# A change to a kernel

A Trainium2 kernel in raw Bass. Each change is traced through the code before it is run; then its result is given, and at the end why.

## The inputs

The reference program's inputs, by name, type and shape:

~~~text
x: float32 [8, 256, 128]
ctx_1024: float32 [8, 256, 128]
g_xattn: float32 [4]
g_ffn: float32 [4]
L0_xattn_igate_kernel: float32 [384, 4]
L0_xattn_igate_bias: float32 [4]
L0_xattn_fgate_kernel: float32 [384, 4]
L0_xattn_fgate_bias: float32 [4]
L0_xattn_rms_scale: float32 [32]
L0_ffn_router_w: float32 [128, 8]
L0_ffn_w1: float32 [8, 128, 512]
L0_ffn_b1: float32 [8, 512]
L0_ffn_w2: float32 [8, 512, 128]
L0_ffn_b2: float32 [8, 128]
L0_ffn_gamma: float32 [8, 128]
L0_ffn_beta: float32 [8, 128]
L1_xattn_Wq: float32 [128, 128]
L1_xattn_Wk: float32 [128, 128]
L1_xattn_Wv: float32 [128, 128]
L1_ffn_router_w: float32 [32, 128]
L1_ffn_router_bias: float32 [32]
L1_ffn_gate_w: float32 [32, 128, 128]
L1_ffn_up_w: float32 [32, 128, 128]
L1_ffn_down_w: float32 [32, 128, 128]
L1_ffn_sgate_w: float32 [512, 128]
L1_ffn_sup_w: float32 [512, 128]
L1_ffn_sdown_w: float32 [128, 512]
L2_xattn_Wq: float32 [128, 128]
L2_xattn_Wkv: float32 [16, 128]
L2_xattn_Wc: float32 [128, 128]
L2_ffn_q_w: float32 [128, 128]
L2_ffn_q_b: float32 [128]
L2_ffn_k_w: float32 [128, 64]
L2_ffn_k_b: float32 [64]
L2_ffn_v_w: float32 [128, 64]
L2_ffn_v_b: float32 [64]
L2_ffn_o_w: float32 [128, 128]
L2_ffn_o_b: float32 [128]
L2_ffn_router_w: float32 [128, 8]
L2_ffn_router_b: float32 [8]
L2_ffn_w1: float32 [8, 128, 256]
L2_ffn_b1: float32 [8, 256]
L2_ffn_w2: float32 [8, 256, 128]
L2_ffn_b2: float32 [8, 128]
L3_xattn_Wq: float32 [128, 128]
L3_xattn_bq: float32 [128]
L3_xattn_Wk: float32 [128, 128]
L3_xattn_bk: float32 [128]
L3_xattn_Wv: float32 [128, 128]
L3_xattn_bv: float32 [128]
L3_ffn_gate_w: float32 [8, 128]
L3_ffn_lb_bias: float32 [8]
L3_ffn_w1: float32 [8, 128, 128]
L3_ffn_w2: float32 [8, 128, 128]
L3_ffn_cfc: float32 [128, 128]
L3_ffn_cproj: float32 [128, 128]
~~~

## The kernel

This version passes the check below. Parts that the changes do not touch are left out, as marked.

~~~python
from contextlib import ExitStack
import numpy as np
import concourse.bass as bass
from concourse import mybir
F32 = mybir.dt.float32
F16 = mybir.dt.float16
BF16 = mybir.dt.bfloat16
U32 = mybir.dt.uint32
ALU = mybir.AluOpType
ACT = mybir.ActivationFunctionType
X_AXIS = mybir.AxisListType.X
P = 128
B, S, D = 8, 256, 128
N = B * S
T = N // P
CH = 512
NC_ = N // CH
TC = CH // P
# ... lines 19 to 24 stand in the diff
    def __init__(self, sem):
        self.sem, self.n = sem, 0
    def inc(self, ins):
        ins.then_inc(self.sem, 1)
        self.n = self.n + 1
    def link(self, eng, ins):
        self.inc(ins)
# ... lines 32 to 38 stand in the diff
        if loads is not None:
# ... lines 40 to 45 stand in the diff
            for t in range(T):
                st.inc(nc.vector.bn_stats(k.stats[:, t, :], k.x[:, t, :]))
            dve.wait_ge(st.sem, st.n)
            for t in range(T):
                st.inc(nc.vector.bn_aggr(k.mv[:, t, :], k.stats[:, t, :]))
            dve.wait_ge(st.sem, st.n)
            nc.vector.tensor_scalar(k.std[:, :], k.mv[:, :, 1], LN_EPS, None, ALU.add).then_inc(k.ln_var, 1)
            dve.wait_ge(k.ln_std, c0 + 1)
            st.link(dve, nc.vector.reciprocal(k.rstd[:, :], k.std[:, :]))
            for t in range(T):
                nc.vector.tensor_scalar(k.xn[:, t, :], k.x[:, t, :], k.mv[:, t, 0:1], k.rstd[:, t:t + 1],
                                        ALU.subtract, ALU.mult).then_inc(k.ln_xn, 1)
        @block.tensor
        def _(pe):
            for t in range(T):
                pe.wait_ge(k.ln_xn, c0 * T + t + 1)
                nc.tensor.transpose(k.ps[:, t // TC, (t % TC) * P:(t % TC + 1) * P], k.xn[:, t, :],
                                    k.ident[:, :]).then_inc(k.ln_tp, 1)
        @block.scalar
        def _(act):
            act.wait_ge(k.ln_var, c0 + 1)
            nc.scalar.activation(k.std[:, :], k.std[:, :], ACT.Sqrt).then_inc(k.ln_std, 1)
            for c in range(NC_):
                act.wait_ge(k.ln_tp, c0 * T + TC * (c + 1))
                nc.scalar.activation(k.xnT[:, c * CH:(c + 1) * CH], k.ps[:, c, :], ACT.Copy)
def setup(nc, k):
    loads = [(k.attn[:, :, :], k.d["ctx"].rearrange("(t p) d -> p t d", p=P)),
             (k.ident[:, :], k.d["ident"]), (k.gates_raw[:, :], k.d["g_all"]),
             (k.misc[:, 0:S + P], k.d["cmask"]),
             (k.x[:, :, :], k.d["x"].rearrange("(t p) d -> p t d", p=P))]
    with nc.Block() as block:
        @block.sync
        def _(sp):
            for dst, src in loads:
                sp.dma_start(dst, src).then_inc(k.setup_in, 16)
        @block.tensor
        def _(pe):
            pe.wait_ge(k.setup_in, 16 * len(loads))
            for t in range(T):
                nc.tensor.transpose(k.ps[:, t // TC, (t % TC) * P:(t % TC + 1) * P], k.attn[:, t, :],
                                    k.ident[:, :]).then_inc(k.ctx_tp, 1)
        @block.scalar
        def _(act):
            act.wait_ge(k.setup_in, 16 * len(loads))
            nc.scalar.activation(k.tanh_g[:, :], k.gates_raw[:, :], ACT.Tanh)
            for c in range(NC_):
                act.wait_ge(k.ctx_tp, TC * (c + 1))
                nc.scalar.activation(k.ctxT[:, c * CH:(c + 1) * CH], k.ps[:, c, :], ACT.Copy)
        @block.gpsimd
        def _(pool):
            nc.gpsimd.memset(k.sel[:, :], 0.0).then_inc(k.sel_zero, 1)
            nc.gpsimd.memset(k.NM[:, :, :, :], 0.0)
            nc.gpsimd.memset(k.keys[:, :], 0.0)
            nc.gpsimd.memset(k.misc[:, 6 * S:7 * S], 0.0)
        @block.vector
        def _(dve):
            dve.wait_ge(k.setup_in, 16 * len(loads))
            nc.vector.tensor_copy(k.cmask[:, :], k.misc[:, 0:S + P])
            nc.vector.tensor_copy(k.identb[:, :], k.ident[:, :])
def load_first(k, sp):
    loads = [(k.w[n][:], k.d[n]) for n in k.w if n.startswith("l0")] + [(k.identh[:, :], k.d["identh"])]
    k.first_n = 16 * (len(loads) + 1)
    for dst, src in loads:
        sp.dma_start(dst, src).then_inc(k.first_in, 16)
    sp.wait_ge(k.sel_zero, 1)
    sp.dma_start(k.sel32[:, :], k.d["sel32"]).then_inc(k.first_in, 16)
def load_rest(k, sp):
    loads = [(k.consts[:, :], k.d["consts"]), (k.iota[:, :], k.d["iota"])]
    loads += [(k.w[n][:], k.d[n]) for n in k.w if not n.startswith("l0")]
    k.rest_n = 16 * len(loads)
    for dst, src in loads:
        sp.dma_start(dst, src).then_inc(k.rest_in, 16)
# ... lines 118 to 120 left out
        def _(pe):
            pe.wait_ge(loaded, count)
        @block.scalar
        def _(act):
            act.wait_ge(loaded, count)
        @block.gpsimd
        def _(pool):
            pool.wait_ge(loaded, count)
        @block.vector
        def _(dve):
            dve.wait_ge(loaded, count)
def mlstm(nc, k):
# ... lines 133 to 135 left out
    SC = float(1.0 / np.sqrt(HD))
# ... lines 137 to 149 left out
    s_w, s_g, s_ps, s_f, s_tp, s_st, s_L, s_d, s_c, s_o, s_nrm, s_v, s_var, s_std = [
        k.sem("l0_" + n) for n in ("gate_w", "gate_mm", "gate_act", "gate_dve", "gate_tp", "scores", "logdecay",
                                   "decay", "weighted", "out", "normed", "values", "var", "std")]
    s_tt, s_keys = k.sem("l0_gate_cols"), k.sem("l0_keys")
# ... lines 154 to 165 left out
        at = k.attn[:, 2 * b:2 * b + 2, :].rearrange("p t (h e) -> p t h e", h=NH)
# ... lines 167 to 173 left out
    with nc.Block() as block:
        @block.sync
        def _(sp):
            for t in range(T):
                sp.dma_start(Vm[:, t, :, 0:HD], k.d["ctx"][t * P:(t + 1) * P, :].rearrange("p (h e) -> p h e", h=NH)
                             ).then_inc(s_v, 16)
            load_rest(k, sp)
        @block.gpsimd
        def _(pool):
            nc.gpsimd.memset(Vm[:, :, :, HD:HD + 1], 1.0).then_inc(s_v, 1)
        @block.tensor
        def _(pe):
# ... lines 186 to 194 left out
            for i, src in enumerate((a_, em)):
# ... lines 196 to 226 left out
            pe.wait_ge(s_v, 16 * T + 1)
# ... lines 228 to 233 left out
        def _(act):
            st = k.act_steps
            for h in (0, 1):
                copy_keys(h, lambda dst, src: nc.scalar.activation(dst, src, ACT.Copy))
            act.wait_ge(s_g, 1)
            st.link(act, nc.scalar.activation(f_[:, :], k.ps[R:2 * R, 6, 0:S], ACT.Identity, bias=gb[0:R, 1:2]))
            nc.scalar.activation(nf[:, :], f_[:, :], ACT.Abs).then_inc(s_ps, 1)
            act.wait_ge(s_ps, 1)
            st.link(act, nc.scalar.activation(ex[:, :], nf[:, :], ACT.Exp, scale=-1.0))
            nc.scalar.activation(cs[:, :], ex[:, :], ACT.Ln, bias=1.0).then_inc(s_ps, 1)
            act.wait_ge(s_f, 1)
            nc.scalar.activation(em[:, :], M_[:, :], ACT.Exp, scale=-1.0).then_inc(s_f, 1)
            act.wait_ge(s_tt, 1)
            for r in range(R):
                act.wait_ge(s_L, r + 1)
                if r >= 2:
                    act.wait_ge(s_c, r - 1)
                lg = k.ps[:, 2 + r % 2, :]
                nc.scalar.activation(dT[r % 2][:, 0:S], lg[:, 0:S], ACT.Exp, bias=aT[:, 0, r:r + 1])
                nc.scalar.activation(dT[r % 2][:, S:W3], lg[:, S:W3], ACT.Exp, bias=aT[:, 1, r:r + 1]).then_inc(s_d, 1)
            act.wait_ge(s_var, 1)
            nc.scalar.activation(ss, ss, ACT.Sqrt).then_inc(s_std, 1)
# ... lines 256 to 292 left out
    out, at = {}, 0
# ... lines 294 to 297 left out
class Weights:
    LIFT = 2048.0
    STAGE = 1024
    def __init__(self, k, cfg):
        self.k, self.cfg = k, cfg
# ... lines 303 to 305 left out
        half = k.big[:, self.dn:self.dn + self.up].bitcast(F16)
# ... lines 307 to 310 left out
        end = 16 * N // 2
        self.ring = [k.big[:, end - (i + 1) * self.STAGE:end - (i + 1) * self.STAGE + self.cols] for i in range(2)]
        assert self.pieces * self.experts == E and self.cols <= self.STAGE and self.dn + self.up <= end - 2 * self.STAGE
        self.s_in = [k.sem(f"{cfg['tag']}_piece_in{i}") for i in range(2)]
        self.s_hi, self.s_rest, self.s_done = [k.sem(f"{cfg['tag']}_piece_{n}") for n in ("hi", "rest", "split")]
    def load(self, sp, p):
        if p >= 2:
            sp.wait_ge(self.s_done, p - 1)
        sp.dma_start(self.ring[p % 2], self.k.d[self.cfg["tag"] + "_up"][:, p * self.cols:(p + 1) * self.cols]
# ... lines 320 to 328 left out
    def down(self, e, f):
        at = (e * self.cfg["nf"] + f) * P
        return self.k.big[:, at:at + P]
    def up_cols(self, e, f):
        at = (e * self.nub + f) * P
        return slice(at, at + P)
def load_layer(nc, k, cfg, sp):
    tag, E, per = cfg["tag"], cfg["E"], cfg["nf"] * P
    width = k.d[tag + "_aux"].shape[1]
    sp.dma_start(k.aux[:, 0:width], k.d[tag + "_aux"]).then_inc(k.aux_in, 16)
    k.aux_n += 1
    k.w_n += 1
    for p in range(2):
        cfg["weights"].load(sp, p)
    for q in range(4):
        a, b = E * q // 4 * per, E * (q + 1) // 4 * per
        sp.dma_start(k.big[:, a:b], k.d[tag + "_dn"][:, a:b]).then_inc(k.w_in[q], 16)
def route(nc, k, cfg):
# ... lines 347 to 357 left out
    one = k.small[:, 24 * T:25 * T]
    idx_i = k.idx_i[:, :].rearrange("p (t j) -> p t j", j=8)
    G = k.G[:, :, 0:E]
    gT = k.V[0:E, 0:N]
    s_mm, s_arg, s_exp, s_g, s_tp, s_ev, s_b = [k.sem(f"{tag}_r_{n}") for n in
# ... lines 363 to 365 left out
    s_xh = k.sem(f"{tag}_x_hi")
    with nc.Block() as block:
        @block.gpsimd
        def _(pool):
            weights.split(nc, pool, 0)
            pool.wait_ge(s_xh, 1)
            nc.gpsimd.tensor_tensor(k.xl, src, k.xh, ALU.subtract)
            weights.split(nc, pool, 1)
        @block.sync
        def _(sp):
            load_layer(nc, k, cfg, sp)
        @block.tensor
        def _(pe):
            pe.wait_ge(k.aux_in, 16 * k.aux_n)
            for t in range(T):
                mm = nc.tensor.matmul(k.ps[:, 7, t * E:(t + 1) * E], src[:, t * P:(t + 1) * P], a["router"],
                                      start=True, stop=True)
            mm.then_inc(s_mm, 1)
            if has_bias_rows:
                pe.wait_ge(s_g, 1)
                for t in range(T):
                    mm = nc.tensor.transpose(k.ps[0:E, t // TC, (t % TC) * P:(t % TC + 1) * P], G[:, t, :], k.ident[:, :])
                mm.then_inc(s_tp, 1)
                pe.wait_ge(s_ev, 1)
                for t in range(T):
                    mm = nc.tensor.matmul(k.ps[:, t // TC, (t % TC) * P:(t % TC + 1) * P], gT[:, t * P:(t + 1) * P],
                                          a["bias_rows"][0:E, :], start=True, stop=True)
                mm.then_inc(s_b, 1)
        @block.scalar
        def _(act):
            nc.scalar.activation(k.xh, src, ACT.Copy).then_inc(s_xh, 1)
            act.wait_ge(s_xh, 1)
            nc.scalar.activation(k.xs, k.xh, ACT.Copy, scale=1.0 / Weights.LIFT)
            act.wait_ge(s_arg, 1)
            nc.scalar.activation(w, w, ACT.Exp, scale=-1.0 if kind == "sigmoid" else 1.0).then_inc(s_exp, 1)
            if kind == "softmax_all":
                nc.scalar.activation(eq, eq, ACT.Exp).then_inc(s_exp, 1)
            if has_bias_rows:
                act.wait_ge(s_tp, 1)
                nc.scalar.activation(gT, k.ps[0:E, 0:4, :].rearrange("p a b -> p (a b)"), ACT.Copy).then_inc(s_ev, 1)
                act.wait_ge(s_b, 1)
                nc.scalar.activation(k.attn[:, :, :], k.ps[:, 0:4, :].rearrange("p a (t d) -> p (a t) d", d=D), ACT.Copy)
        @block.vector
        def _(dve):
# ... lines 410 to 424 left out
            dve.wait_ge(st.sem, st.n)
            for t in range(T):
                st.inc(nc.vector.max_index(idx_i[:, t, :], top[:, t, :], pick[:, t, :]))
            dve.wait_ge(st.sem, st.n)
# ... lines 429 to 472 left out
def moe(nc, k, cfg):
# ... lines 474 to 491 left out
    s_up, s_act, s_h, s_dn, s_cb, s_xb, s_R, s_var, s_rs, s_ch, s_ser = [k.sem(f"{tag}_{n}") for n in
# ... lines 493 to 501 left out
    with nc.Block() as block:
        @block.sync
        def _(sp):
            for p in range(2, weights.pieces):
                weights.load(sp, p)
        @block.tensor
        def _(pe):
            def chunk(c):
                for e in range(E + 1):
                    if e < E:
# ... lines 512 to 515 left out
                        for f in range(nub):
# ... lines 517 to 526 left out
                            for n, (w, x) in enumerate(terms):
# ... lines 528 to 545 left out
        def _(act):
            def chunk(c):
                for e in range(E):
                    if kind in ("swiglu", "relu2"):
                        act.wait_ge(s_up, c * (E * nub) + e * nub + 1)
                        if not (first(c) and e < R):
                            act.wait_ge(s_h, c * E + e - R + 1)
                        nc.scalar.activation(SG[e % R], k.ps[:, (e * nub) % nU, :],
                                             ACT.Silu if kind == "swiglu" else ACT.Relu).then_inc(s_act, 1)
                    else:
                        if not (first(c) and e < R):
                            act.wait_ge(s_dn, c * E + e - R + 1)
                        for f in range(nf):
                            i = e * nub + f
                            act.wait_ge(s_up, c * (E * nub) + i + 1)
                            nc.scalar.activation(H[e % R][:, f, :], k.ps[:, i % nU, :], ACT.Gelu,
                                                 bias=a["b1"][:, e * nf + f:e * nf + f + 1]).then_inc(s_act, 1)
            chunks(act, chunk)
# ... lines 564 to 673 left out
                if first(c):
                    size.append(st.n - base)
            chunks(dve, chunk)
def slot(e):
    return slice(e, e + 1)
CFG0 = dict(tag="l0f", E=8, route_E=8, K=2, nf=4, nub=4, piece=2, kind="gelu_ln", route="softmax_top", tanh=1,
            src=lambda k: k.xnT[:, :], gate_col=slot,
            aux=[("router", 8), ("b1", 32), ("gamma", 8 * D), ("b2", 8 * D), ("bias_rows", D)])
CFG1 = dict(tag="l1f", E=36, route_E=32, K=4, nf=1, nub=2, piece=4, kind="swiglu", route="softmax_all", tanh=3,
            guard=(ALU.max, 1e-12), src=lambda k: k.xnT[:, :], gate_col=slot,
            aux=[("router", 32), ("router_bias", 32)])
CFG2 = dict(tag="l2f", E=8, route_E=8, K=2, nf=2, nub=2, piece=4, kind="gelu", route="softmax_all", tanh=5,
            guard=(ALU.add, 1e-8), src=lambda k: k.xnT[:, :], gate_col=slot,
            aux=[("router", 8), ("router_bias", 8), ("b1", 16), ("bias_rows", D)])
CFG3 = dict(tag="l3f", E=9, route_E=8, K=2, nf=1, nub=1, piece=3, kind="relu2", route="sigmoid", tanh=7,
            src=lambda k: k.xnT[:, :], gate_col=slot,
            aux=[("router", 8), ("router_bias", 8)])
def ffn(cfg):
    def stage(nc, k):
        cfg["weights"] = Weights(k, cfg)
        route(nc, k, cfg)
        moe(nc, k, cfg)
    return stage
NHEAD = 16
class Split:
    def __init__(self, k, tag, n_q, n_all, bias_q, bias_k, sign_q, sign_k, dest):
        self.k, self.n, self.dest = k, n_all, dest
        self.late_ring = 4
        self.q = n_q
        self.bias, self.sign = (bias_q, bias_k), (sign_q, sign_k)
        self.s_mm, self.s_hi, self.s_out = (k.sem(f"{tag}_{n}") for n in ("proj", "split_hi", "split"))
        self.hi = k.hi
        self.v = k.misc
    def side(self, i):
        return 0 if i < self.q else 1
    ring = lambda self, i: self.late_ring if i >= self.q else 4
    def bank(self, i):
        return self.k.ps[:, i % self.ring(i), :]
    def tensor_ready(self, pe, i):
        if i >= 4:
            pe.wait_ge(self.s_out, max(i - self.ring(i) + 1, self.q if self.ring(i) < 4 else 0))
    def scalar(self, nc, act, i):
        act.wait_ge(self.s_mm, i + 1)
        if i >= 2:
            act.wait_ge(self.s_out, i - 1)
        b = self.bias[self.side(i)]
        hi = self.hi[:, i % 2, :]
        if b is None:
            nc.scalar.activation(hi, self.bank(i), ACT.Copy).then_inc(self.s_hi, 1)
        else:
            col = b(i)
            nc.scalar.activation(hi, self.bank(i), ACT.Identity, bias=col)
            nc.scalar.activation(self.v[:, (i % 2) * CH:(i % 2 + 1) * CH], self.bank(i), ACT.Identity,
                                 bias=col).then_inc(self.s_hi, 1)
    def vector(self, nc, dve, i):
        dve.wait_ge(self.s_hi, i + 1)
        b = self.bias[self.side(i)]
# ... lines 731 to 736 stand in the diff
    wq = k.w[tag + "_q"]
    wk = k.w[tag + "_k"]
# ... lines 739 to 745 stand in the diff
    KZ = k.big[:, :].bitcast(F16).rearrange("p (g j n) -> p g j n", g=4, j=HG)
    Prb = [k.P4[:, i * 1024:(i + 1) * 1024].rearrange("p (j t q) -> p j t q", j=2, t=2) for i in range(4)]
    mx = k.small[:, 0:16].rearrange("p (r t j) -> p r t j", r=2, t=2)
    c0 = 0 if kd == 8 else 2
    order = [(g, c) for g in range(4) for c in range(NC_)]
    qdest = lambda i: k.Qs[:, i // NC_, (i % NC_) * CH:(i % NC_ + 1) * CH]
    kdest = lambda i: k.Kst[:, ((i - nq) // NC_) % 2, ((i - nq) % NC_) * CH:((i - nq) % NC_ + 1) * CH]
# ... lines 753 to 759 stand in the diff
        hooks = sel(nc, k, cfg, sp_, V)
# ... lines 761 to 772 stand in the diff
                g, c = divmod(i, NC_)
                sp_.tensor_ready(pe, i)
                nc.tensor.matmul(sp_.bank(i), wq[:, g * P:(g + 1) * P], src_q[:, c * CH:(c + 1) * CH], start=True,
                                 stop=True).then_inc(sp_.s_mm, 1)
            if sel:
                hooks["pe"](pe)
                return
            for i in range(nq, nq + nk):
                g, c = divmod(i - nq, NC_)
                sp_.tensor_ready(pe, i)
                nc.tensor.matmul(sp_.bank(i), wk[:, g * P:(g + 1) * P], src_k[:, c * CH:(c + 1) * CH], start=True,
                                 stop=True).then_inc(sp_.s_mm, 1)
            nv = VH * dv
            for t in range(T):
                if t % TC == 0 and t >= 3 * TC:
                    pe.wait_ge(s_vc, t // TC - 2)
                o = k.ps[:, 4 + (t // TC) % 3, (t % TC) * P:(t % TC) * P + nv]
                mm = nc.tensor.matmul(o, src_k[:, t * P:(t + 1) * P], wv[:, 0:nv], start=True, stop=bv is None)
                if bv is not None:
                    mm = nc.tensor.matmul(o, k.w["ones"][0:1, :], bv[0:1, 0:nv], start=False, stop=True)
                mm.then_inc(s_v, 1)
        @block.scalar
        def _(act):
            for i in range(nq):
                sp_.scalar(nc, act, i)
            if sel:
                hooks["act"](act)
                return
            for i in range(nq, nq + nk):
                sp_.scalar(nc, act, i)
            act.wait_ge(s_ones, 1)
            for q in range(NC_):
                act.wait_ge(s_v, TC * (q + 1))
                pv = k.ps[:, 4 + q % 3, :].rearrange("p (t n) -> p t n", t=TC)
                for t in range(TC):
                    ins = nc.scalar.activation(V[:, TC * q + t, :, 0:dv], pv[:, t, 0:VH * dv].rearrange("p (h e) -> p h e", h=VH), ACT.Copy)
# ... lines 809 to 816 stand in the diff
                hooks["dve"](dve)
                return
            for i in range(nq, nq + nk):
                if i - nq >= 2 * NC_ and (i - nq) % NC_ == 0:
                    dve.wait_ge(s_place[(i - nq) // NC_ % 2], 16 * HG * ((i - nq) // NC_ // 2))
# ... lines 822 to 828 stand in the diff
                    r = slice(BLK * j + 2, BLK * j + BLK)
                    sp.dma_start(KZ[r, g, j, :], k.Kst[r, g % 2, :]).then_inc(s_place[g % 2], 16)
            for g in range(min(KG, 2)):
                sp.wait_ge(s_place[g], 16 * HG * (KG // 2 if KG > 1 else 1))
    s_mx, s_rd, s_hi, s_nm, s_mt, s_qa, s_st, s_ex, s_pv, s_no, s_rc, s_oc, s_oz, s_vg = [k.sem(f"{tag}_{n}") for n in
        ("max_scores", "maxima", "max_hi", "max_parts", "turned", "q_shifted", "scores_T", "probs", "out", "normed",
         "recip", "out_copied", "out_zeroed", "v_staged")]
    MT = k.ps[:, 7, 0:P].bitcast(F16)
    OUTT = k.ps[:, 6, 0:S]
    OT = k.OT
    GH = 1 if mqa else HG
    VG = [k.small[:, 128 + 80 * i:128 + 80 * i + 2 * GH * (dv + 1)].rearrange("p (t j e) -> p t j e", t=2, j=GH) for i in range(2)]
    TP = k.ps[:, 7, S:2 * S].rearrange("p (t j r) -> p t j r", t=2, r=BLK)
    rs = k.small[:, 16:24].rearrange("p (t j) -> p t j", t=2)
    kz_g = (lambda g: 0) if mqa else (lambda g: g)
    def back(b, g, by):
        return (b, g - by) if g >= by else (b - 1, g + 4 - by)
    def live(b):
        return not (isinstance(b, int) and (b < 0 or b >= B))
    def early(b, g, j):
        return isinstance(b, int) and 4 * b + g < j
    def sweep(eng, step):
        for g in range(4):
            step(0, g)
        with eng.Fori(1, B) as b:
            for g in range(4):
                step(b, g)
        for g in range(3):
            step(B, g)
    with nc.Block() as block:
        @block.gpsimd
        def _(pool):
            def step(b, g):
                if not live(b):
                    return
                if not early(b, g, 2):
                    pool.wait_ge(s_pv, 8 * b + 2 * g - 2)
                    nc.gpsimd.tensor_tensor(k.pjunk[:, g:g + 1], k.consts[:, 0:1], k.consts[:, 0:1], ALU.add)
                nc.gpsimd.tensor_copy(VG[g % 2], V[:, bass.ds(2 * b, 2), 0:1 if mqa else NHEAD, :][:, :, 0 if mqa else 4 * g:1 if mqa else 4 * g + 4, :]
                                      ).then_inc(s_vg, 1)
            sweep(pool, step)
        @block.tensor
        def _(pe):
            def max_scores(b, g, js):
                for j in js:
                    if not (early(b, g, 1) and j < 2):
                        pe.wait_ge(s_rd, 16 * b + 4 * g + j - 1)
                    for t in range(2):
                        mm = nc.tensor.matmul(k.ps[:, j % 2, t * S:(t + 1) * S], k.Qs[:, g, bass.ds(b * S + t * P, P)],
                                              KZ[:, kz_g(g), j, bass.ds(b * S, S)], start=True, stop=True)
                    mm.then_inc(s_mx, 1)
            def turn(b, g):
                b1, g1 = back(b, g, 1)
                b3, g3 = back(b, g, 3)
                if live(b1):
                    pe.wait_ge(s_nm, 4 * b1 + g1 + 1)
                    if not early(b1, g1, 1):
                        pe.wait_ge(s_qa, 4 * b1 + g1)
# ... lines 887 to 899 left out
            def scores_T(b, g, hc):
# ... lines 901 to 904 left out
                for jj in range(2):
                    for t in range(2):
                        mm = nc.tensor.matmul(k.ps[:, 2 + 2 * hc + jj, t * S:(t + 1) * S],
                                              KZ[:, kz_g(g), 2 * hc + jj, bass.ds(b * S + t * P, P)], k.Qaug[:, g % 2, :],
                                              start=True, stop=True)
                mm.then_inc(s_st, 1)
            def weigh(b, g, hc):
# ... lines 912 to 919 left out
                for t in range(2):
                    for jj in range(2):
                        j = 2 * hc + jj
                        mm = nc.tensor.matmul(OUTT[BLK * j:BLK * j + dv + 1, :],
                                              VG[g % 2][:, t, 0 if mqa else j, :],
# ... lines 925 to 944 left out
        def _(act):
            def step(b, g):
                b1, g1 = back(b, g, 1)
                b2, g2 = back(b, g, 2)
                for hc in range(2):
                    if hc and live(b2):
                        act.wait_ge(s_pv, 8 * b2 + 2 * g2 + 2)
                        if not early(b2, g2, 2):
                            act.wait_ge(s_mt, 4 * b2 + g2 + 1)
                        nc.scalar.activation(OT[:, g2 % 2, :], OUTT, ACT.Copy).then_inc(s_oc, 1)
                    if not live(b1):
                        continue
                    act.wait_ge(s_st, 8 * b1 + 2 * g1 + hc + 1)
                    if not early(b1, g1, 2):
                        act.wait_ge(s_pv, 8 * b1 + 2 * g1 + hc - 3)
                    nc.scalar.activation(Prb[(2 * g1 + hc) % 4].rearrange("p j t q -> p (j t q)"),
                                         k.ps[:, 2 + 2 * hc:4 + 2 * hc, :].rearrange("p a b -> p (a b)"),
                                         ACT.Exp, scale=scale).then_inc(s_ex, 1)
            sweep(act, step)
        @block.vector
        def _(dve):
# ... lines 966 to 970 left out
            def parts(b, g):
                nm = k.NM[:, g % 2, :, :].rearrange("p t (j r) -> p t j r", r=BLK)
# ... lines 973 to 975 left out
                nc.vector.tensor_scalar(nm[:, :, :, 0], mx[:, g % 2, :, :], -1.0 / SHIFT, None, ALU.mult).then_inc(s_hi, 1)
                dve.wait_ge(s_hi, 4 * b + g + 1)
                nc.vector.scalar_tensor_tensor(nm[:, :, :, 1], mx[:, g % 2, :, :], -1.0 / SHIFT, nm[:, :, :, 0],
# ... lines 979 to 984 left out
            def normalise(b, g):
# ... lines 986 to 990 left out
                at = k.attn[:, bass.ds(2 * b, 2), 4 * g * dv:4 * (g + 1) * dv].rearrange("p t (j e) -> p t j e", j=HG)
                nc.vector.tensor_tensor(at, TP[:, :, :, 0:dv], rs.unsqueeze(3).to_broadcast([P, 2, HG, dv]),
# ... lines 993 to 1014 left out
def select_kv(nc, k, cfg, split, V):
# ... lines 1016 to 1021 left out
    s_qf, s_qc, s_sc, s_oh, s_km, s_kc, s_tm, s_tc, s_mv, s_vc = [k.sem(f"{tag}_{n}") for n in
# ... lines 1023 to 1025 left out
    def pe_part(pe):
# ... lines 1027 to 1031 left out
        def pick(b):
# ... lines 1033 to 1050 left out
            if b >= 2:
                pe.wait_ge(s_vc, b - 1)
# ... lines 1053 to 1070 left out
    def act_part(act):
# ... lines 1072 to 1074 left out
        def pick(b):
# ... lines 1076 to 1080 left out
            nc.scalar.activation(V[:, 2 * b:2 * b + 2, 0, 0:8], k.ps[:, 2 + b % 2, 0:16].rearrange(
                "p (t e) -> p t e", t=2), ACT.Copy).then_inc(s_vc, 1)
# ... lines 1083 to 1117 left out
def project_out(nc, k, cfg):
    s_tp, s_cp, s_mm = [k.sem(f"{cfg['tag']}_o_{n}") for n in ("tp", "copied", "mm")]
# ... lines 1120 to 1122 left out
        def _(pe):
            pe_turn(pe)
            for t in range(T):
                if t % TC == 0:
                    pe.wait_ge(s_cp, t // TC + 1)
                nc.tensor.matmul(k.ps[:, 4 + t // TC, (t % TC) * P:(t % TC + 1) * P], k.xnT[:, t * P:(t + 1) * P],
                                 k.w["l2x_c"][:, :], start=True, stop=True).then_inc(s_mm, 1)
        @block.scalar
        def _(act):
            act_turn(act, s_cp)
        @block.vector
        def _(dve):
            for c in range(NC_):
                dve.wait_ge(s_mm, TC * (c + 1))
                xs = k.x[:, TC * c:TC * (c + 1), :]
                nc.vector.scalar_tensor_tensor(xs, k.ps[:, 4 + c, :].rearrange("p (t d) -> p t d", d=D),
                                               k.tanh_g[:, 4:5], xs, ALU.mult, ALU.add)
def project_latent(nc, k, cfg):
    s_tp, s_cp, s_mm = [k.sem(f"{cfg['tag']}_o_{n}") for n in ("tp", "copied", "mm")]
    LAT = NHEAD * cfg["dv"]
    aoT = k.V[0:LAT, 0:N]
# ... lines 1144 to 1146 left out
        def _(pe):
            pe_turn(pe)
            for c in range(NC_):
                pe.wait_ge(s_cp, c + 1)
                nc.tensor.matmul(k.ps[:, 4 + c, :], k.w["l2m_o"][0:LAT, :], aoT[:, c * CH:(c + 1) * CH], start=True,
                                 stop=True).then_inc(s_mm, 1)
        @block.scalar
        def _(act):
            act_turn(act, s_cp)
            for c in range(NC_):
                act.wait_ge(s_mm, c + 1)
                nc.scalar.activation(k.xnT[:, c * CH:(c + 1) * CH], k.ps[:, 4 + c, :], ACT.Identity,
                                     bias=k.w["l2m_ob"][:, 0:1])
A2 = dict(tag="l2x", kd=8, dv=8, scale=float(1 / np.sqrt(8.0)), mqa=True, self=False, select=select_kv, finish=project_out)
A2M = dict(tag="l2m", kd=4, dv=4, scale=0.5, mqa=False, self=True, finish=project_latent)
A1 = dict(tag="l1x", kd=8, dv=8, scale=float(1 / np.sqrt(8.0)), mqa=False, self=False, add=2)
A3 = dict(tag="l3x", kd=8, dv=8, scale=float(1 / np.sqrt(128.0)), mqa=False, self=False, add=6)
def attend(cfg):
    return lambda nc, k: attention(nc, k, cfg)
def program(nc, d, out, stages=99):
    with ExitStack() as ctx:
# ... lines 1168 to 1170 left out
        def sb(name, shape, dt=F32):
            return ctx.enter_context(nc.sbuf_tensor(name, shape, dt))
        def sem(name):
            return ctx.enter_context(nc.semaphore(name))
        stage_sems = []
        def stage_sem(name):
            handle = nc.alloc_semaphore(name=name)
            stage_sems.append(handle)
            return handle
        def retire_stage_sems():
            with nc.Block() as block:
                @block.gpsimd
                def _(pool):
                    for handle in stage_sems:
                        nc.gpsimd.sem_clear(handle)
            for handle in stage_sems:
                nc.release_semaphore(handle)
            stage_sems.clear()
        k.sem = stage_sem
        k.x, k.xn = sb("x", [P, T, D]), sb("xn", [P, T, D])
        k.xnT, k.ctxT = sb("xnT", [P, N]), sb("ctxT", [P, N])
        k.attn = sb("attn", [P, T, D])
        k.V = sb("V", [P, T * 16 * 9])
        k.Qs = sb("Qs", [P, 4, N], F16)
        k.Kst = sb("Kst", [P, 2, N], F16)
        k.big = sb("big", [P, 16 * N // 2])
        k.P4 = sb("P4", [P, 4 * 1024])
        k.misc = sb("misc", [P, 2048])
        k.small = sb("small", [P, 512])
        k.zeros = sb("zeros", [P, S])
        k.Qaug = sb("Qaug", [P, 2, S], F16)
        k.OT = sb("OT", [P, 2, S])
        k.NM = sb("NM", [P, 2, 2, P], F16)
        k.stats, k.mv = sb("stats", [P, T, 6]), sb("mv", [P, T, 2])
        k.std, k.rstd = sb("std", [P, T]), sb("rstd", [P, T])
        k.ident, k.identh, k.identb = sb("ident", [P, P]), sb("identh", [P, P], F16), sb("identb", [P, P], BF16)
        k.cmask = sb("cmask", [P, S + P], BF16)
        k.sel32, k.sel = k.big[0:32, 0:32 * P], k.big[:, 0:32 * P]
        k.keys = k.big[:, 32 * P:32 * P + 4 * N]
        k.G = sb("G", [P, T, 36])
        k.idx_i = sb("idx_i", [P, 8 * T], U32)
        k.acc = sb("acc", [P, CH])
        k.aux = k.Qs[:, :, :].rearrange("p g n -> p (g n)").bitcast(F32)
        half = k.Kst[:, :, :]
        k.xh, k.xl = half[:, 0, :], half[:, 1, :]
        k.xs = k.Qs[:, 3, :]
        k.hi = sb("hi", [P, 2, CH], F16)
        k.junk, k.pjunk = sb("junk", [P, 8]), sb("pjunk", [P, 8])
        k.iota = sb("iota", [P, S])
        k.consts = sb("consts", [P, 8])
        k.gates_raw, k.tanh_g = sb("gates_raw", [P, 8]), sb("tanh_g", [P, 8])
        k.ps = ctx.enter_context(nc.psum_tensor("ps", [P, 8, CH], F32))
        k.w = {n: sb("w_" + n, list(d[n].shape)) for n in SMALL_WEIGHTS}
        k.ln_var, k.ln_std, k.ln_xn, k.ln_tp = sem("ln_var"), sem("ln_std"), sem("ln_xn"), sem("ln_tp")
        k.setup_in, k.first_in, k.rest_in, k.sel_zero, k.ctx_tp, k.out_done = sem("setup_in"), sem("first_in"), sem("rest_in"), sem("sel_zero"), sem("ctx_tp"), sem("out_done")
        k.aux_in, k.w_in = sem("aux_in"), [sem(f"w_in{q}") for q in range(4)]
        k.aux_n = k.w_n = 0
# ... lines 1228 to 1237 stand in the diff
            if n == 0:
                await_loads(nc, k.rest_in, k.rest_n)
        with nc.Block() as block:
            @block.sync
            def _(sp):
                sp.dma_start(out.rearrange("(t p) d -> p t d", p=P), k.x[:, :, :]).then_inc(k.out_done, 16)
                sp.wait_ge(k.out_done, 16)
SMALL_WEIGHTS = ["l0_gate", "l0_gbias", "l0_rms", "ones", "l1x_q", "l1x_k", "l1x_v", "l3x_q", "l3x_k", "l3x_v", "l3x_b", "l3x_bv",
                 "l2m_q", "l2m_k", "l2m_v", "l2m_b", "l2m_bv", "l2m_o", "l2m_ob", "l2x_q", "l2x_k", "l2x_full", "l2x_c"]
# ... lines 1247 to 1253 stand in the diff
    c["identh"] = np.eye(P, dtype=np.float16)
    key, qry = np.arange(P)[:, None], np.arange(P)[None, :]
    tri = np.where(qry < key, NEG, 0.0)
    c["cmask"] = np.concatenate([tri, np.zeros((P, P)), tri], 1).astype(np.float32)
    c["iota"] = np.broadcast_to(np.arange(S, dtype=np.float32), (P, S)).copy()
    sel = np.zeros((32, 32, P), np.float32)
    sel[np.arange(32), np.arange(32)] = 1.0
    c["sel32"] = sel.reshape(32, 32 * P)
    cons = np.zeros((P, 8), np.float32)
    row = np.arange(P) % BLK - 2
    for i, (kd, lo) in enumerate(((8, 2), (8, 1), (4, 2), (4, 1))):
        cons[:, i] = np.where((row >= lo * kd) & (row < (lo + 1) * kd), -1.0, 0.0)
    c["consts"] = cons
    return c
def layouts(i):
    o = {}
    f = lambda a: np.ascontiguousarray(a, dtype=np.float32)
    o["x"], o["ctx"] = f(i["x"]).reshape(N, D), f(i["ctx_1024"]).reshape(N, D)
    g = np.stack([f(i["g_xattn"]), f(i["g_ffn"])], 1).reshape(1, 8)
    o["g_all"] = np.repeat(g, P, 0)
    w = np.zeros((P, 3, 92), np.float32)
    for n, name in enumerate(("igate", "fgate")):
        w[:, :, 28 + 32 * n:32 + 32 * n] = f(i[f"L0_xattn_{name}_kernel"]).reshape(3, D, 4).transpose(1, 0, 2)
    o["l0_gate"] = w.reshape(P, 3 * 92)
    b = np.zeros((P, 2), np.float32)
    for n, name in enumerate(("igate", "fgate")):
        b[0:32, n] = np.tile(f(i[f"L0_xattn_{name}_bias"]), 8)
    o["l0_gbias"] = b
    o["l0_rms"] = np.broadcast_to(np.tile(f(i["L0_xattn_rms_scale"]), 4), (P, D)).copy()
    def rows(a):
        return np.concatenate([f(a), np.zeros((P - a.shape[0], a.shape[1]), np.float32)], 0)
    def spread(a):
        return np.repeat(f(a).reshape(1, -1), P, 0)
    def hidden_cols(a):
        return f(a).reshape(-1, P).T
    def tile_rows(a):
        e, ff, dd = a.shape
        return f(a).reshape(e, ff // P, P, dd).transpose(2, 0, 1, 3).reshape(P, e, -1)
    def cat(*parts):
        return np.concatenate(parts, 2).reshape(P, -1)
    tr = lambda a: f(a).transpose(2, 0, 1)
    o["l0f_aux"] = np.concatenate([f(i["L0_ffn_router_w"]), hidden_cols(i["L0_ffn_b1"]), spread(i["L0_ffn_gamma"]),
                                   spread(i["L0_ffn_b2"]), rows(i["L0_ffn_beta"])], 1)
    o["l0f_up"], o["l0f_dn"] = cat(f(i["L0_ffn_w1"]).transpose(1, 0, 2)), cat(tile_rows(i["L0_ffn_w2"]))
    o["l1f_aux"] = np.concatenate([f(i["L1_ffn_router_w"]).T, spread(i["L1_ffn_router_bias"])], 1)
    four = lambda a: f(a).reshape(4, P, D)
    o["l1f_up"] = cat(*(np.concatenate([tr(x), tr(four(y))], 1) for x, y in (
        (i["L1_ffn_gate_w"], i["L1_ffn_sgate_w"]), (i["L1_ffn_up_w"], i["L1_ffn_sup_w"]))))
    o["l1f_dn"] = cat(np.concatenate([tr(i["L1_ffn_down_w"]),
                                      f(i["L1_ffn_sdown_w"]).T.reshape(4, P, D).transpose(1, 0, 2)], 1))
    o["l2f_aux"] = np.concatenate([f(i["L2_ffn_router_w"]), spread(i["L2_ffn_router_b"]), hidden_cols(i["L2_ffn_b1"]),
                                   rows(i["L2_ffn_b2"])], 1)
    o["l2f_up"], o["l2f_dn"] = cat(f(i["L2_ffn_w1"]).transpose(1, 0, 2)), cat(tile_rows(i["L2_ffn_w2"]))
    o["l3f_aux"] = np.concatenate([f(i["L3_ffn_gate_w"]).T, spread(i["L3_ffn_lb_bias"])], 1)
    o["l3f_up"], o["l3f_dn"] = [cat(np.concatenate([tr(x), f(y).T[:, None, :]], 1)) for x, y in (
        (i["L3_ffn_w1"], i["L3_ffn_cfc"]), (i["L3_ffn_w2"], i["L3_ffn_cproj"]))]
    def blocks(a, kd):
        a = f(a).reshape(a.shape[0], -1, kd)
        z = np.zeros(a.shape[:2] + (BLK,), np.float32)
# ... lines 1313 to 1315 left out
    def bias_cols(q, kk, kd):
        return np.concatenate([blocks(np.asarray(v).reshape(1, -1), kd).reshape(-1, P).T for v in (q, kk)], 1)
    o["ones"] = np.ones((P, P), np.float32)
# ... lines 1319 to 1328 left out
    o["l2x_k"] = np.concatenate([blocks(np.tile(wkv[:, 0:8], (1, HG)), 8), wkv[:, 8:16]], 1)
    o["l2x_full"], o["l2x_c"] = f(i["L2_xattn_Wq"]).T, f(i["L2_xattn_Wc"]).T
    return o
def kernel(**inputs):
# ... lines 1333 to 1336 left out
    for name, a in {**constants(), **layouts(inputs)}.items():
        a = np.ascontiguousarray(a)
        arrays[f"in_{name}"] = a
        d[name] = nc.dram_tensor(f"in_{name}", a.shape, mybir.dt.from_np(a.dtype), kind="ExternalInput").ap()
    out = nc.dram_tensor("out_x", (N, D), F32, kind="ExternalOutput").ap()
# ... lines 1342 to 1344 left out
~~~

## The check

Each version is built for the chip and then run in the instruction-level simulator with its race detector on. The run must end, and the outputs must be finite and agree with the reference within bounds. A version can fail by a data race, a semaphore race, a deadlock, NaN or inf, wrong values, a read of memory that it has not written, or a refusal by the build. The simulator fills memory that was never written with NaN and refuses most reads of bytes that still belong to an earlier tile.

## Change 1, to the kernel above

~~~diff
--- before.py
+++ after.py
@@ -19,6 +19,7 @@
 BLK = 32
 HG = P // BLK
 SHIFT = 1024.0
+SHIFT_PAIR = float(np.full(2, SHIFT, np.float16).view(np.float32)[0])
 NEG = -1e30
 LN_EPS = 1e-5
 class Steps:
@@ -32,7 +33,7 @@
         eng.wait_ge(self.sem, self.n)
 class Ctx:
     pass
-def layer_norm(nc, k, loads=None):
+def layer_norm(nc, k, loads=None, zeroed=0):
     k.ln_calls += 1
     c0 = k.ln_calls - 1
     with nc.Block() as block:
@@ -40,6 +41,10 @@
             @block.sync
             def _(sp):
                 loads(sp)
+        if zeroed:
+            @block.gpsimd
+            def _(pool):
+                nc.gpsimd.memset(k.big[:, 0:zeroed], 0.0)
         @block.vector
         def _(dve):
             st = k.dve_steps
@@ -731,6 +736,8 @@
         v = self.bank(i) if b is None else self.v[:, (i % 2) * CH:(i % 2 + 1) * CH]
         nc.vector.scalar_tensor_tensor(self.dest(i), self.hi[:, i % 2, :], self.sign[self.side(i)], v, ALU.mult,
                                        ALU.add).then_inc(self.s_out, 1)
+def key_groups(cfg):
+    return 1 if cfg["mqa"] else 4
 def attention(nc, k, cfg):
     tag, kd, dv, scale, mqa = cfg["tag"], cfg["kd"], cfg["dv"], cfg["scale"], cfg["mqa"]
     src_q, src_k = k.xnT, (k.xnT if cfg["self"] else k.ctxT)
@@ -739,7 +746,7 @@
     wv = k.w[tag + "_v"] if tag + "_v" in k.w else None
     bias = k.w.get(tag + "_b")
     bv = k.w.get(tag + "_bv")
-    KG = 1 if mqa else 4
+    KG = key_groups(cfg)
     VH = 1 if mqa else NHEAD
     nq, nk = 16, KG * NC_
     V = k.V[:, 0:T * VH * (dv + 1)].rearrange("p (t h e) -> p t h e", t=T, h=VH)
@@ -753,7 +760,7 @@
     sp_ = Split(k, tag, nq, nq + nk, (lambda i: bias[:, i // NC_:i // NC_ + 1]) if bias is not None else None,
                 (lambda i: bias[:, 4 + (i - nq) // NC_:5 + (i - nq) // NC_]) if bias is not None else None,
                 k.consts[:, c0:c0 + 1], k.consts[:, c0 + 1:c0 + 2], lambda i: qdest(i) if i < nq else kdest(i))
-    s_kz, s_v, s_vc, s_ones = [k.sem(f"{tag}_{n}") for n in ("k_zeroed", "v", "v_copied", "ones")]
+    s_const, s_v, s_vc, s_ones = [k.sem(f"{tag}_{n}") for n in ("k_constants", "v", "v_copied", "ones")]
     s_place = [k.sem(f"{tag}_k_placed{n}") for n in range(2)]
     sel = cfg.get("select")
     if sel:
@@ -761,12 +768,11 @@
     with nc.Block() as block:
         @block.gpsimd
         def _(pool):
-            n0 = KG * HG * N // 2
             nc.gpsimd.memset(V[:, :, :, dv:dv + 1], 1.0).then_inc(s_ones, 1)
-            nc.gpsimd.memset(k.big[:, 0:n0 // 2], 0.0).then_inc(s_kz, 1)
-            pool.wait_ge(s_kz, 2)
+            pool.wait_ge(s_ones, 1)
+            pairs = k.big[:, :].rearrange("p (g j n) -> p g j n", g=4, j=HG)
             for j in range(HG):
-                nc.gpsimd.memset(KZ[BLK * j:BLK * j + 2, 0:KG, j, :], SHIFT).then_inc(s_kz, 1)
+                nc.gpsimd.memset(pairs[BLK * j:BLK * j + 2, 0:KG, j, :], SHIFT_PAIR).then_inc(s_const, 1)
         @block.tensor
         def _(pe):
             for i in range(nq):
@@ -809,8 +815,6 @@
                 ins.then_inc(s_vc, 1)
         @block.vector
         def _(dve):
-            n0 = KG * HG * N // 2
-            nc.vector.memset(k.big[:, n0 // 2:n0], 0.0).then_inc(s_kz, 1)
             for i in range(nq):
                 sp_.vector(nc, dve, i)
             if sel:
@@ -822,7 +826,7 @@
                 sp_.vector(nc, dve, i)
         @block.sync
         def _(sp):
-            sp.wait_ge(s_kz, 2 + HG)
+            sp.wait_ge(s_const, HG)
             for g in range(KG):
                 sp.wait_ge(sp_.s_out, nq + NC_ * (g + 1))
                 for j in range(HG):
@@ -1228,10 +1232,10 @@
         k.dve_steps, k.act_steps = Steps(sem("dve_steps")), Steps(sem("act_steps"))
         setup(nc, k)
         plan = STAGES[:stages]
-        for n, stage in enumerate(plan):
+        for n, (stage, key_groups) in enumerate(plan):
             if n and n % 4 == 0:
                 retire_stage_sems()
-            layer_norm(nc, k, (lambda sp: load_first(k, sp)) if n == 0 else None)
+            layer_norm(nc, k, (lambda sp: load_first(k, sp)) if n == 0 else None, key_groups * HG * N // 2)
             if n == 0:
                 await_loads(nc, k.first_in, k.first_n)
             stage(nc, k)
@@ -1247,7 +1251,8 @@
 def latent_ffn(nc, k):
     attention(nc, k, A2M)
     ffn(CFG2)(nc, k)
-STAGES = [mlstm, ffn(CFG0), attend(A1), ffn(CFG1), attend(A2), latent_ffn, attend(A3), ffn(CFG3)]
+STAGES = [(mlstm, 0), (ffn(CFG0), 0), (attend(A1), key_groups(A1)), (ffn(CFG1), 0), (attend(A2), key_groups(A2)),
+          (latent_ffn, key_groups(A2M)), (attend(A3), key_groups(A3)), (ffn(CFG3), 0)]
 def constants():
     c = {}
     c["ident"] = np.eye(P, dtype=np.float32)
~~~

### Trace

1. Hunks in order.
   - Constant `SHIFT_PAIR`: two fp16 copies of `SHIFT` viewed as one fp32.
   - `layer_norm` gains `zeroed=0`.
   - Its block gains a GpSimd body, `nc.gpsimd.memset(k.big[:, 0:zeroed], 0.0)`, with no semaphore.
   - New function `key_groups(cfg)`; `attention` takes `KG` from it.
   - `s_kz` becomes `s_const`.
   - GpSimd part of attention: the half memset of `k.big` and its wait go; a wait on `s_ones` and fp32 memsets through `pairs` come in.
   - Vector part: the other half memset goes.
   - Sync part: the wait becomes `s_const >= HG`.
   - `program` unpacks `(stage, key_groups)` and passes a column count; `STAGES` holds pairs.

2. Value of `SHIFT_PAIR`. fp16 1024 is 2^10: exponent field 25, mantissa 0, so 0x6400. The pair is 0x64006400. As fp32 its exponent field is 0xC8 = 200 and its mantissa 0x006400, so the value is about 2^73 × 1.003, finite and normal. `float(...)` widens it exactly, and narrowing to fp32 gives the same bits. Could fp32 arithmetic inside the engine change them? A normal fp32 passes fp32 unchanged. Every fp16 half then reads 1024, the value that `SHIFT` wrote before.

3. Do `pairs` and `KZ` name the same bytes? `k.big` is `[P, 16 * N // 2]`, which is 16384 fp32 columns with N = 2048. `pairs` with g=4, j=4 has n = 1024 fp32, 4096 bytes. `KZ` with the same g and j has n = 2048 fp16, 4096 bytes. Slot (g, j) starts at byte (4g + j) × 4096 in both. For j=0, partitions 0 and 1; j=1, 32 and 33; j=3, 96 and 97. With KG = 4 the operand is 2 partitions × 4 × 1024 with group step 4096 elements, which is under the 16-bit limit of 32767 that the Trainium skill's SBUF page gives for a step. With KG = 1 the group dimension has size 1. The bytes match the former memset exactly.

4. How much is zeroed? `key_groups * HG * N // 2`: for A1, A2M and A3, 4 × 4 × 2048 / 2 = 16384, all of `k.big`. For A2, 1 × 4 × 2048 / 2 = 4096, which is group 0's four slots. The removed pair covered `0:n0//2` and `n0//2:n0` with the same n0, so the same span. The engine is GpSimd on SBUF, dtype fp32, which is legal.

5. Which stages receive it? `STAGES` indices: 0 mlstm 0, 1 ffn 0, 2 A1 4, 3 ffn 0, 4 A2 1, 5 latent 4, 6 A3 4, 7 ffn 0. `if zeroed:` is false for index 0, which matters because `k.sel` and `k.keys` live in `k.big` there, and `load_first` is sending `sel32` into it during that very block. No memset is emitted, so those bytes survive. The latent stage calls `attention(nc, k, A2M)` first and `ffn(CFG2)` afterwards, so its zeros come before A2M and the weights come after.

6. Names. In `program` the loop target `key_groups` is local and an int, used only in the multiplication. In `attention`, `key_groups(cfg)` resolves to the module function. `STAGES` calls the module function after A1, A2, A2M and A3 are defined, and each has `mqa`. `plan = STAGES[:stages]` still slices a list. No printed line still uses `s_kz`; some attention lines are left out, and nothing is claimed about them.

7. Is the earlier memset ordered after the previous stage's reads of `k.big`? Before index 2, `moe` of CFG0 has PE reading the weights from `k.big`, and GpSimd and others working on the ring. The memset has no wait, so everything rests on the block boundary. Does that boundary cover completion? In `setup`, the last ScalarE read `k.ps[:, c, :]` has no increment, while the next `layer_norm` has PE transposing into the same banks after waiting only on `k.ln_xn`, which Vector raises. Vector waits there for no ScalarE read of `ctx`. That version passes the race detector, so a block end orders all engines through completion. The same boundary separates moe's PE reads and the memset. The DMAs into `k.big` must land before the matmuls and splits that use them; their wait lines are left out, but the weights were read in the moe block.

8. Inside the `layer_norm` block, does anything else touch `k.big`? Vector uses `stats`, `mv`, `std`, `rstd`, `x`, `xn`; PE uses `xn`, `ident`, `ps`; ScalarE uses `std`, `ps`, `xnT`. The sync body exists only at index 0. None overlaps. A shared SBUF port with Vector costs time only.

9. Zero memset against the constants. The memset of `KZ` rows 32j and 32j+1 in attention overwrites zeros from the earlier GpSimd instruction. The Trainium skill warns that consecutive Pool instructions are no barrier between Q7 cores. Here a block end lies between them, and each core in any case writes its own partitions. It closes on the boundary of step 7.

10. Zero memset against the placement DMAs. `sp.dma_start(KZ[r, g, j, :], ...)` writes partitions 32j+2 to 32j+31. Formerly `sp.wait_ge(s_kz, 2 + HG)` covered both zero memsets and four constants. Now the zeros are in an earlier block and the DMA is in the attention block, so order holds. The constants lie on other partitions than the DMA's rows; the wait still covers them.

11. Semaphore counts. `s_const` gets one increment per j, four in total, all from GpSimd; the only printed wait is `HG` = 4, the full count. `s_ones` gets one increment; GpSimd and ScalarE both wait for 1. GpSimd waits on its own preceding memset, with nothing behind it in a cycle. Sync then waits on `s_out`, raised by Vector, whose chain no longer begins with a memset and waits only on `s_hi`. No cycle appears.

12. Do the score matmuls see constants finished? PE reads `KZ` in the following block. Sync waits `s_const >= 4` and `s_place` in the attention block, and the block end follows. Rows outside the DMA and constants do not exist: 2 + 30 = 32 per band in slot j, and other bands in slot j keep the zeros. For A2 only g = 0 is read through `kz_g`, which is covered.

13. Does anything between the zeroing and attention's block write `k.big`? For index 2, `stage` calls `attention` directly, whose printed lines before the block create views and semaphores. For A2, `sel(nc, k, cfg, sp_, V)` runs first and its opening lines are left out; the printed parts touch `V` and `ps`. `retire_stage_sems` at index 4 runs before `layer_norm` and only clears semaphores. At index 4 the new stage's semaphores are allocated later, as before.

14. Weighing. The riskiest access is the unwaited memset of `k.big` against moe's reads just before it; the block boundary that `setup` to `layer_norm` already depends on closes it. Span, bit pattern, counts and names agree. Left-out lines in `select_kv` and attention are the remaining doubt. The forecast is a pass.

Verdict before the run: it passes the check (chance of passing: 91 in 100).

### Result

The version passed the check.

## Why change 1 passed

A near version failed with a data race:

~~~text
RaceCondition: Serialization hazard (Pool instruction with Q7 core 2 writing SBUF partitions 32-47 then Pool instruction with Q7 core 0 writing SBUF partitions 32-47): the earlier instruction is Pool instruction #120 and engine Pool is only synchronized with Pool instructions through #119 when the current instruction issues; two Q7 cores both reading, or both writing, the same 16 SBUF partitions at the same time can corrupt data and hang the Pool engine (seen on trn2 hardware). Make the Pool engine wait for the earlier instruction's completion before it issues the current one.
Earlier instruction:
[cut]
~~~

From that version to this one:

~~~diff
--- before.py
+++ after.py
@@ -770,4 +770,5 @@
         def _(pool):
             nc.gpsimd.memset(V[:, :, :, dv:dv + 1], 1.0).then_inc(s_ones, 1)
+            pool.wait_ge(s_ones, 1)
             pairs = k.big[:, :].rearrange("p (g j n) -> p g j n", g=4, j=HG)
             for j in range(HG):
@@ -1252,5 +1253,5 @@
     ffn(CFG2)(nc, k)
 STAGES = [(mlstm, 0), (ffn(CFG0), 0), (attend(A1), key_groups(A1)), (ffn(CFG1), 0), (attend(A2), key_groups(A2)),
-          (latent_ffn, 0), (attend(A3), key_groups(A3)), (ffn(CFG3), 0)]
+          (latent_ffn, key_groups(A2M)), (attend(A3), key_groups(A3)), (ffn(CFG3), 0)]
 def constants():
     c = {}
~~~

The riskiest place is the Pool body of `attention`. `nc.gpsimd.memset(V[:, :, :, dv:dv + 1], 1.0)` starts at partition 0, so Q7 core 2 writes partitions 32-47. The j = 1 constant memset, `pairs[BLK * j:BLK * j + 2, 0:KG, j, :]`, starts at partition 32. Cores are counted from the operand's start, so core 0 writes there. `pool.wait_ge(s_ones, 1)` makes the `V` memset complete first.

The near version lacks that line. Its message names exactly this pair of cores on partitions 32-47, with the earlier instruction #120 unsynchronised; the message does not print #120, but in this body only the `V` memset puts core 2 on partitions 32-47, since each constant memset has two partitions and so uses core 0 alone. The rule is the message's: Pool must wait before another core writes the same 16 partitions, though the bytes differ.

The old kernel was protected by `pool.wait_ge(s_kz, 2)`, which stood after the `V` memset and Pool's own zero memset and before the constants. The four constant memsets need no wait between them, since each covers only two partitions, from starts at 0, 32, 64 and 96, so no two of them write the same 16 partitions.

The zero memset of `k.big` is an earlier Pool instruction in another block. The message reports Pool synchronised through #119, which fits the block end covering it.

Both versions differ in a second line, `(latent_ffn, 0)`, which leaves A2M's `KZ` unzeroed by its layer norm. What that alone does is not run.

On a chip. No chip run of this version is shown, and a pass in the simulator leaves that open.

The trace in hindsight. The forecast was right, but the trace missed the `V` memset against the constants, which decides this case. Step 11 read `pool.wait_ge(s_ones, 1)` only as a possible cycle.

Step 9, "each core in any case writes its own partitions", is false: at j = 1 core 0 writes partitions 32 and 33, where core 2 wrote from a start of 0. Its block end still orders the zeros.

Step 11, "waits only on `s_hi`", is false: Vector also waits on `s_place`, from group 2 on, for 16 × 4 = 64. Sync places groups 0 and 1 without it, so no cycle follows.

Step 7 guessed the block end's force from a passing run, and its example does not show it. Vector raises `k.ln_xn` only after `dve.wait_ge(k.ln_std, c0 + 1)`, and ScalarE raises `k.ln_std` behind its reads of `k.ps` in `setup`, so those reads are ordered before the transposes without the block end. Step 14 repeats that dependence. Steps 6, 13 and 14 rested partly on left-out lines; the pass settles those doubts in the simulator only.

To carry over. When a change removes a wait between two Pool compute instructions that both write, or both read, compare their start partitions: an operand starting at 32 puts core 0 where core 2 worked for an operand starting at 0, so Pool needs a wait for the first or an explicit drain even if the bytes differ.
